# A change to a kernel

A Trainium2 kernel in Tile for eight cores. Each change is traced through the code before it is run; then its result is given, and at the end why.

## The inputs

From the reference program:

~~~python
kernel_name = 'mk_seq_preln_d1_jaxref_r8_80a1b8'
~~~

The reference program's inputs, by name, type and shape, before any split over the cores:

~~~text
L0_attn_x: bfloat16 [8, 512, 128]
L0_attn_Wq: bfloat16 [128, 128]
L0_attn_bq: bfloat16 [128]
L0_attn_Wk: bfloat16 [128, 128]
L0_attn_bk: bfloat16 [128]
L0_attn_Wv: bfloat16 [128, 128]
L0_attn_bv: bfloat16 [128]
L0_attn_Wo: bfloat16 [128, 128]
L0_attn_bo: bfloat16 [128]
L0_ffn_Wr: bfloat16 [8, 128]
L0_ffn_br: bfloat16 [8]
L0_ffn_W1: bfloat16 [8, 512, 128]
L0_ffn_b1: bfloat16 [8, 512]
L0_ffn_W2: bfloat16 [8, 128, 512]
L0_ffn_b2: bfloat16 [8, 128]
L0_ffn_gamma: bfloat16 [128]
L0_ffn_beta: bfloat16 [128]
~~~

## The kernel

This version passes the check below.

~~~python
import contextlib
import ml_dtypes
import numpy as np
import concourse.bass as bass
import concourse.tile as tile
from concourse import mybir
F32 = mybir.dt.float32
BF = mybir.dt.bfloat16
I32 = mybir.dt.int32
U32 = mybir.dt.uint32
ALU = mybir.AluOpType
AF = mybir.ActivationFunctionType
AX = mybir.AxisListType
ET = mybir.EngineType
PSUM = bass.MemoryType.PSUM
SCALE = float(1.0 / np.sqrt(8.0))
EPS = 1e-5
SAFE = 60.0
UNSCALED = (8,8,8,4)
def input_shard_spec():
    m = ("core_a", "core_b", "hbm")
    return {
        "L0_attn_x": (m, None, None),
        "L0_ffn_W1": (m, None, None),
        "L0_ffn_W2": (m, None, None),
        "L0_ffn_b1": (m, None),
    }
class Plan:
    CAPS = {"s": 3, "o": 3, "v": 2, "y": 2, "x": 8}
    QUEUES = ("PE", "ACT", "DVE", "POOL")
    def __init__(self, slots):
        self.slots, self.tasks, self.held = slots, [], {}
    def add(self, eng, dur, fn, deps=(), prio=0, cat=None, nb=1, slot=None):
        engs = (eng,) if isinstance(eng, str) else eng
        durs = (dur,) if isinstance(dur, (int, float)) else dur
        t = dict(engs=engs, durs=durs, fn=fn, deps=list(deps), prio=prio, cat=cat, nb=nb, slot=slot, users=[], fin=None, eng=None, n=len(self.tasks))
        self.tasks.append(t)
        return t
    @staticmethod
    def lat(a, b):
        if a == b:
            return 0 if a == "PE" else 130
        return 200 if a == "PE" else 180 if b == "PE" else 140
    def released(self, holder, k=0):
        if holder is None:
            return 0
        users = holder["users"][k:k + 1] if holder["cat"] == "s" else holder["users"]
        if holder["fin"] is None or any(u["fin"] is None for u in users):
            return None
        return max([holder["fin"]] + [u["fin"] + 180 for u in users])
    def run(self):
        free = dict.fromkeys(self.QUEUES, 0)
        slots = {c: [] for c in self.slots}
        banks = [(self.held.get(i), 0) for i in range(8)]
        todo = list(self.tasks)
        while todo:
            best = None
            for t in todo:
                if any(d["fin"] is None for d in t["deps"]):
                    continue
                at, pick = 0, []
                if t["slot"]:
                    h = slots[t["slot"]]
                    if len(h) >= self.slots[t["slot"]]:
                        at = self.released(h[-self.slots[t["slot"]]])
                        if at is None:
                            continue
                if t["cat"]:
                    known = sorted((r, i) for i, r in enumerate(self.released(*b) for b in banks) if r is not None)
                    if len(known) < t["nb"]:
                        continue
                    pick = [i for _, i in known[:t["nb"]]]
                    at = max(at, known[t["nb"] - 1][0])
                    mine = [self.released(*b) for b in banks if b[0] and b[0]["cat"] == t["cat"]]
                    cap = self.CAPS[t["cat"]]
                    if t["cat"] == "s" and t["prio"] < -3 + 30 * 0.001:
                        cap = 5
                    if t["cat"] == "o":
                        nxt = next((o for o in todo if o["cat"] == "s"), None)
                        cap = 6 if nxt is None else 3
                    over = len(mine) + t["nb"] - cap
                    if over > 0:
                        rel = sorted(r for r in mine if r is not None)
                        if len(rel) < over:
                            continue
                        at = max(at, rel[over - 1])
                opt = None
                for e, d in zip(t["engs"], t["durs"]):
                    es = self.QUEUES if e == "ALL" else () if e == "NET" else (e,)
                    b = max([at] + [free[x] for x in es] + [w["fin"] + self.lat(w["eng"], e) for w in t["deps"]])
                    if opt is None or b + d < opt[1]:
                        opt = (b, b + d, e, es)
                key = (opt[0], t["prio"], t["n"])
                if best is None or key < best[0]:
                    best = (key, t, opt, pick)
            assert best is not None, [t["n"] for t in todo]
            _, t, (b, f, e, es), pick = best
            t["start"], t["fin"], t["eng"], t["banks"] = b, f, e, pick
            for x in es:
                free[x] = f
            for k, i in enumerate(pick):
                banks[i] = (t, k)
            if t["slot"]:
                slots[t["slot"]].append(t)
            todo.remove(t)
        for t in sorted(self.tasks, key=lambda t: (t["start"], t["n"])):
            t["fn"](t)
def kernel(tc, ins, outs):
    nc = tc.nc
    out = outs[0]
    I = {k[3:]: v for k, v in ins.items()}
    x = I["attn_x"]
    V, G, A, T = nc.vector, nc.gpsimd, nc.scalar, nc.tensor
    tab = np.zeros((128, 280), np.float32)
    tab[:, 0:128] = np.eye(128)
    for p in range(128):
        tab[p, 128 + 8 * (p // 8):128 + 8 * (p // 8) + 8] = 1.0
        tab[p, 256 + p // 8] = 1.0
        tab[p, 272:280] = np.arange(8)
    tab_d = nc.inline_tensor(tab, name="tabd")
    idb_d = nc.inline_tensor(np.eye(128).astype(ml_dtypes.bfloat16), name="idbd")
    with contextlib.ExitStack() as st:
        cp = st.enter_context(tc.tile_pool(name="const", bufs=1))
        wk = st.enter_context(tc.tile_pool(name="work", bufs=4))
        wk3 = st.enter_context(tc.tile_pool(name="work3", bufs=4))
        wp = st.enter_context(tc.tile_pool(name="wprob", bufs=8))
        bank = st.enter_context(tc.tile_pool(name="bank", bufs=1, space=PSUM))
        B = [bank.tile([128, 512], F32, name=f"bank{i}") for i in range(8)]
        def view(i, shape=(128, 512), dt=F32):
            n = int(np.prod(shape[1:]))
            ap = B[i][:].bitcast(BF)[:, 0:n] if dt == BF else B[i][:, 0:n]
            return ap.rearrange("p (a b) -> p a b", b=shape[2]) if len(shape) == 3 else ap
        x_sb = cp.tile([128, 4, 128], BF, name="x_sb")
        nc.sync.dma_start(out=x_sb[:, 0:2, :], in_=x[0, 0:256, :].rearrange("(p c) d -> p c d", p=128))
        nc.scalar.dma_start(out=x_sb[:, 2:4, :], in_=x[0, 256:512, :].rearrange("(c p) d -> p c d", p=128))
        identb = cp.tile([128, 128], BF, name="identb")
        nc.sync.dma_start(out=identb[:], in_=idb_d[:, :])
        wsm = cp.tile([128, 4, 128], BF, name="wsm")
        nc.sync.dma_start(out=wsm[:, 1, :], in_=I["attn_Wk"][:, :])
        nc.scalar.dma_start(out=wsm[:, 0, :], in_=I["attn_Wq"][:, :])
        A.preload_act_table_set("natural_log_exp_and_others")
        bqk = cp.tile([128, 2], BF, name="bqk")
        nc.gpsimd.dma_start(out=bqk[:, 1:2], in_=I["attn_bk"][:].rearrange("(p o) -> p o", o=1))
        nc.gpsimd.dma_start(out=bqk[:, 0:1], in_=I["attn_bq"][:].rearrange("(p o) -> p o", o=1))
        nc.sync.dma_start(out=wsm[:, 2, :], in_=I["attn_Wv"][:, :])
        cst = cp.tile([128, 280], F32, name="cst")
        nc.sync.dma_start(out=cst[:], in_=tab_d[:, :])
        W1s = cp.tile([128, 4, 128], BF, name="W1s")
        nc.sync.dma_start(out=W1s[:], in_=I["ffn_W1"][0].rearrange("(fi p) d -> p fi d", p=128))
        W2s = cp.tile([128, 512], BF, name="W2s")
        nc.sync.dma_start(out=W2s[:], in_=I["ffn_W2"][0])
        def bcast(name, ap, n):
            t = cp.tile([128, n], BF, name=name)
            nc.sync.dma_start(out=t[:], in_=ap.partition_broadcast(128))
            return t
        bvB = bcast("bvB", I["attn_bv"][:], 128)
        b1r = cp.tile([4, 128], BF, name="b1r")
        nc.sync.dma_start(out=b1r[:], in_=I["ffn_b1"][0].rearrange("(fi p) -> fi p", p=128))
        nc.sync.dma_start(out=wsm[:, 3, :], in_=I["attn_Wo"][:, :])
        wr = cp.tile([8, 128], BF, name="wr")
        nc.sync.dma_start(out=wr[:], in_=I["ffn_Wr"][:, :])
        br = cp.tile([8, 1], BF, name="br")
        nc.sync.dma_start(out=br[:], in_=I["ffn_br"][:].rearrange("(p o) -> p o", o=1))
        boB = bcast("boB", I["attn_bo"][:], 128)
        b2p = cp.tile([128, 128], BF, name="b2p")
        G.memset(b2p[:], 0.0)
        nc.sync.dma_start(out=b2p[0:8, :], in_=I["ffn_b2"][:, :])
        gammaB = bcast("gammaB", I["ffn_gamma"][:], 128)
        betaB = bcast("betaB", I["ffn_beta"][:], 128)
        identf = cst[:, 0:128]
        hmask = cst[:, 256:272]
        iota8 = cst[:, 272:280]
        warm = cp.tile([128, 512], BF, name="warm")
        V.memset(warm[:], 0.0)
        epst = cp.tile([128, 1], F32, name="epst")
        G.memset(epst[:], EPS)
        onesb = cp.tile([128, 128], BF, name="onesb")
        G.memset(onesb[:], 1.0)
        Va = cp.tile([128, 4, 16, 9], BF, name="Va")
        G.memset(Va[:], 1.0)
        mhalf = cp.tile([128, 1], F32, name="mhalf")
        G.memset(mhalf[:], -0.5)
        econst = cp.tile([128, 1], F32, name="econst")
        G.memset(econst[:], float(np.e))
        xas, rbps = [], []
        for i in range(4):
            t = cp.tile([128, 128], F32, name=f"xa{i}")
            G.memset(t[:, 127:128], 1.0)
            xas.append(t)
            t = cp.tile([128, 128], BF, name=f"rbp{i}")
            G.memset(t[:], 0.0)
            rbps.append(t)
        aslow = cp.tile([128, 4, 16, 8], BF, name="aslow")
        G.memset(aslow[:], 0.0)
        Kzs = [cp.tile([128, 512], BF, name=f"Kz{h}") for h in range(16)]
        ybufs = [cp.tile([128, 128], BF, name=f"yb{c}") for c in range(4)]
        everys = [cp.tile([64, 8, 256] if c > 1 else [128, 8, 128], BF, name=f"every{c}") for c in range(4)]
        wown = [cp.tile([128, 512], BF, name=f"wown{i}") for i in range(2)]
        W1T = cp.tile([128, 8, 512], BF, name="W1T")
        W2T = cp.tile([128, 8, 512], BF, name="W2T")
        cc = st.enter_context(tc.collective(replica_groups=[list(range(8))], shared_outs=[W1T[:], W2T[:]] + [e[:] for e in everys], sems=6))
        def share(i, dst, src, pairs=False):
            if pairs:
                cc.remote_dma_broadcast_einops(dst, src, remote_sem=cc.sems[i], repeat="R (p t) f -> S p R (t f)", sizes={"t": 2})
            else:
                cc.remote_dma_broadcast_einops(dst, src, remote_sem=cc.sems[i], repeat="R p f -> S p R f")
            cc.wait_inc(cc.sems[i], 16, acquire=[dst])
        st1 = cp.tile([128, 4, 6], F32, name="st1")
        mv1 = cp.tile([128, 4, 2], F32, name="mv1")
        rs1 = cp.tile([128, 4], F32, name="rs1")
        xn = cp.tile([128, 4, 128], BF, name="xn")
        bqkf = cp.tile([128, 2], F32, name="bqkf")
        G.tensor_copy(out=bqkf[:], in_=bqk[:])
        WT = cp.tile([128, 4, 128], BF, name="WT")
        xnT = cp.tile([128, 512], BF, name="xnT")
        KT = cp.tile([128, 512], BF, name="KT")
        QT = cp.tile([128, 512], BF, name="QT")
        with tc.manual_schedule(engines={ET.PE, ET.DVE, ET.Activation}):
            pd = view(7)
            for _ in range(7):
                T.matmul(pd, lhsT=warm[:, 0:128], rhs=warm[:], start=True, stop=True)
            for a in range(2):
                cs = slice(2 * a, 2 * a + 2)
                for c in (2 * a, 2 * a + 1):
                    V.bn_stats(out=st1[:, c, :], in_=x_sb[:, c, :])
                for c in (2 * a, 2 * a + 1):
                    V.bn_aggr(out=mv1[:, c, :], in_=st1[:, c, :])
                A.activation(rs1[:, cs], mv1[:, cs, 1], AF.Ln, bias=epst[:])
                A.activation(rs1[:, cs], rs1[:, cs], AF.Exp, scale=-0.5)
            pw = view(0, (128, 2, 128), BF)
            for i in range(2):
                T.transpose(pw[:, i, :], wsm[:, i, :], identb[:])
            A.copy(WT[:, 0:2, :], pw)
            pxs = []
            for a in range(2):
                px = view(1 + a, (128, 256), BF)
                pxs.append(px)
                for c in (2 * a, 2 * a + 1):
                    V.tensor_scalar(out=xn[:, c, :], in0=x_sb[:, c, :], scalar1=mv1[:, c, 0:1], scalar2=rs1[:, c:c + 1], op0=ALU.subtract, op1=ALU.mult)
                    T.transpose(px[:, 128 * (c % 2):128 * (c % 2) + 128], xn[:, c, :], identb[:])
            for a in range(2):
                V.tensor_copy(out=xnT[:, 256 * a:256 * a + 256], in_=pxs[a])
            pk = [view(i, (128, 256)) for i in (3, 5)]
            pq = [view(i, (128, 256)) for i in (4, 6)]
            for a in range(2):
                for o, i in ((pk, 1), (pq, 0)):
                    T.matmul(o[a], lhsT=WT[:, i, :], rhs=xnT[:, 256 * a:256 * a + 256], start=True, stop=True)
        W1p = cp.tile([128, 4, 128], BF, name="W1p")
        WrT = cp.tile([128, 8], F32, name="WrT")
        blkb = cp.tile([128, 128], BF, name="blkb")
        qsq = cp.tile([128, 2, 512], BF, name="qsq")
        unsafe_i = cp.tile([128, 1], I32, name="unsafe_i")
        xb = cp.tile([128, 4, 128], F32, name="xb")
        nmx = cp.tile([128, 2], F32, name="nmx")
        wrp = cp.tile([8, 128], F32, name="wrp")
        wrf = cp.tile([8, 128], F32, name="wrf")
        sfl = cp.tile([128, 1], BF, name="sfl")
        def slow(t):
            fl = nc.values_load(unsafe_i[0:1, 0:1], min_val=0, max_val=1, skip_runtime_bounds_check_because="0/1 flag")
            with tc.If(fl != 0):
                with tc.For_i(0, 16, 1) as h:
                    Ks = wk.tile([128, 512], BF, name="sKz")
                    V.tensor_scalar(out=Ks[:], in0=KT[:], scalar1=hmask[:, bass.ds(h, 1)], scalar2=None, op0=ALU.mult)
                    for c in range(4):
                        s = view(t["banks"][0])
                        T.matmul(s[:], lhsT=QT[:, c * 128:(c + 1) * 128], rhs=Ks[:], start=True, stop=True)
                        m = wk.tile([128, 1], F32, name="sm")
                        V.reduce_max(out=m[:], in_=s[:], axis=AX.X)
                        nm = wk.tile([128, 1], F32, name="snm")
                        V.tensor_scalar(out=nm[:], in0=m[:], scalar1=-SCALE, scalar2=None, op0=ALU.mult)
                        Ps = wk.tile([128, 512], BF, name="sP")
                        A.activation(Ps[:], s[:], AF.Exp, scale=SCALE, bias=nm[:])
                        pt = view(t["banks"][1], (128, 4, 128), BF)
                        for kt in range(4):
                            T.transpose(pt[:, kt, :], Ps[:, kt * 128:(kt + 1) * 128], identb[:])
                        PT = wk.tile([128, 4, 128], BF, name="sPT")
                        V.tensor_copy(out=PT[:], in_=pt[:])
                        o = view(t["banks"][2], (128, 9))
                        for kt in range(4):
                            T.matmul(o[:], lhsT=PT[:, kt, :], rhs=Va[:, kt, bass.ds(h, 1), :].rearrange("p o k -> p (o k)"), start=(kt == 0), stop=(kt == 3))
                        r = wk.tile([128, 1], F32, name="sr")
                        V.reciprocal(r[:], o[:, 8:9])
                        V.tensor_scalar(out=aslow[:, c, bass.ds(h, 1), :].rearrange("p o k -> p (o k)"), in0=o[:, 0:8], scalar1=r[:], scalar2=None, op0=ALU.mult)
        plan = Plan({"P": 8, "hs": 4})
        add = plan.add
        downs = []
        EITHER, RELU, WCP = ("DVE", "ACT"), (600, 480), (335, 480)
        H = {}
        def ps(key, t, shape=(128, 512), dt=F32):
            H[key] = view(t["banks"][0], shape, dt)
            return H[key]
        Qz = [cp.tile([128, 128], BF, name=f"Qz{h}") for h in range(16)]
        kts, qts = [], []
        for a in range(2):
            kts.append(add("ACT", 358, lambda _, a=a: A.activation(KT[:, 256 * a:256 * a + 256], pk[a], AF.Identity, bias=bqkf[:, 1:2]), prio=-9))
            if a == 0:
                qz = [add("DVE", 260, lambda _: V.tensor_scalar(out=Qz[0][:], in0=pq[0][:, 0:128], scalar1=bqkf[:, 0:1], scalar2=hmask[:, 0:1], op0=ALU.add, op1=ALU.mult), prio=-9)]
            qts.append(add("DVE", 393, lambda _, a=a: V.tensor_scalar(out=QT[:, 256 * a:256 * a + 256], in0=pq[a], scalar1=bqkf[:, 0:1], scalar2=None, op0=ALU.add), prio=(-8.9, 0.5)[a]))
            plan.held[3 + 2 * a] = dict(cat=None, fin=0, users=kts[-1:])
            plan.held[4 + 2 * a] = dict(cat=None, fin=0, users=([] if a else qz) + qts[-1:])
        t_kt, t_qt = kts[1], qts[1]
        for h in range(1, 16):
            qz.append(add("DVE", 160, lambda _, h=h: V.tensor_scalar(out=Qz[h][:], in0=QT[:, 0:128], scalar1=hmask[:, h:h + 1], scalar2=None, op0=ALU.mult), [qts[0]], prio=-1 + h * 0.4))
        masks = [add("DVE", 265, lambda _, h=h: V.tensor_scalar(out=Kzs[h][:], in0=KT[:], scalar1=hmask[:, h:h + 1], scalar2=None, op0=ALU.mult), [t_kt, qz[15]], prio=3 + h * 0.1) for h in range(16)]
        def f_pvv(t):
            pvv = ps("pvv", t, (128, 4, 128))
            for c in range(4):
                T.matmul(pvv[:, c, :], lhsT=xnT[:, c * 128:(c + 1) * 128], rhs=WT[:, 2, :], start=True, stop=True)
        def f_va(_):
            V.tensor_tensor(out=Va[:, :, :, 0:8], in0=H["pvv"][:].rearrange("p c (h e) -> p c h e", e=8),
                            in1=bvB[:].rearrange("p (h e) -> p h e", e=8).unsqueeze(1).to_broadcast([128, 4, 16, 8]), op=ALU.add)
        def f_pw2(i):
            return lambda t: T.transpose(ps("pw%d" % i, t, (128, 128), BF), wsm[:, i, :], identb[:])
        wo_here = add("NET", 800, lambda _: None)
        t_wt = {}
        for i in (2, 3):
            t = add("PE", 66, f_pw2(i), [wo_here] if i == 3 else [], prio=1 if i == 2 else 3, cat="o")
            t_wt[i] = add("DVE", 131, lambda _, i=i: V.tensor_copy(out=WT[:, i, :], in_=H["pw%d" % i]), [t], prio=0.1 if i == 2 else 3)
            t["users"] = [t_wt[i]]
        t_pvv = add("PE", 264, f_pvv, [t_wt[2]], prio=1, cat="o")
        t_va = add("DVE", 602, f_va, [t_pvv], prio=0.5)
        t_pvv["users"] = [t_va]
        def f_w1p(_):
            G.tensor_tensor(out=W1p[:, :, 0:127], in0=W1s[:, :, 0:127], in1=W1s[:, :, 127:128].to_broadcast([128, 4, 127]), op=ALU.subtract)
        def f_pb1(t):
            pb1 = ps("pb1", t, (128, 4), BF)
            T.transpose(pb1[:], b1r[:], identb[0:4, 0:4])
        def f_tr(i):
            def f(t):
                p = ps("pt%d" % i, t, (128, 4, 128), BF)
                for j in range(4):
                    T.transpose(p[:, j, :], W1p[:, j, :] if i == 0 else W2s[:, 128 * j:128 * j + 128], identb[:])
            return f
        def cpy(t, out, in_):
            if t["eng"] == "DVE":
                V.tensor_copy(out=out, in_=in_)
            else:
                A.copy(out, in_)
        t_w1p = add("POOL", 1105, f_w1p, prio=1)
        t_xb = add("POOL", 990, lambda _: G.tensor_tensor(out=xb[:], in0=x_sb[:], in1=boB[:].unsqueeze(1).to_broadcast([128, 4, 128]), op=ALU.add), prio=9)
        t_pb1 = add("PE", 13, f_pb1, prio=2, cat="o")
        t_pb1c = add("DVE", 70, lambda _: V.tensor_copy(out=W1p[:, :, 127], in_=H["pb1"][:]), [t_pb1], prio=2)
        t_pb1["users"] = [t_pb1c]
        for i in (1, 0):
            t = add("PE", 264, f_tr(i), [t_w1p, t_pb1c] if i == 0 else [], prio=2, cat="o")
            t_tr = t
            t2 = add(EITHER, WCP, lambda t, i=i: cpy(t, wown[i][:], H["pt%d" % i][:].rearrange("p i f -> p (i f)")), [t], prio=2)
            t["users"] = [t2]
            H["wtr", i] = t_tr
            t_sh = add("POOL", 150, lambda _, i=i: share(i, (W1T if i == 0 else W2T)[:], wown[i][:]), [t2], prio=0)
            H["sh", i] = add("NET", 5500, lambda _: None, [t_sh])
        t_bk = add("POOL", 230, lambda _: G.tensor_copy(out=blkb[:], in_=cst[:, 128:256]), prio=3)
        rm = []
        for i in range(2):
            t_q = add("POOL", 1107, lambda _, i=i: G.tensor_tensor(out=qsq[:, i, :], in0=(QT, KT)[i][:], in1=(QT, KT)[i][:], op=ALU.mult), prio=3)
            t_pn = add("PE", 264, lambda t, i=i: T.matmul(ps(("pn", i), t)[:], lhsT=blkb[:], rhs=qsq[:, i, :], start=True, stop=True), [t_bk, t_q], prio=3, cat="o")
            t_rm = add("DVE", 600, lambda _, i=i: V.reduce_max(out=nmx[:, i:i + 1], in_=H["pn", i][:], axis=AX.X), [t_pn], prio=3)
            t_pn["users"] = [t_rm]
            rm.append(t_rm)
        t = add("DVE", 70, lambda _: V.tensor_tensor(out=nmx[:, 0:1], in0=nmx[:, 0:1], in1=nmx[:, 1:2], op=ALU.mult), rm, prio=3)
        t = add("DVE", 70, lambda _: V.tensor_scalar(out=sfl[:], in0=nmx[:, 0:1], scalar1=(SAFE / SCALE) ** 2, scalar2=None, op0=ALU.is_le), [t], prio=3)
        t_pf = add("PE", 13, lambda t: T.matmul(ps("pf", t)[:, 0:1], lhsT=onesb[:], rhs=sfl[:], start=True, stop=True), [t], prio=3, cat="o")
        t_uns = add("DVE", 66, lambda _: V.tensor_scalar(out=unsafe_i[:], in0=H["pf"][:, 0:1], scalar1=127.5, scalar2=None, op0=ALU.is_lt), [t_pf], prio=3)
        t_pf["users"] = [t_uns]
        def f_wr(_):
            G.tensor_copy(out=wrf[:], in_=wr[:])
            G.tensor_scalar(out=wrp[:, 0:127], in0=wrf[:, 0:127], scalar1=wrf[:, 127:128], scalar2=None, op0=ALU.subtract)
            G.tensor_copy(out=wrp[:, 127:128], in_=br[:])
        t_wr = add("POOL", 1200, f_wr, prio=4)
        t_pwr = add("PE", 13, lambda t: T.transpose(ps("pwr", t, (128, 8))[:], wrp[:], identf[0:8, 0:8]), [t_wr], prio=4, cat="o")
        t_wrT = add("DVE", 73, lambda _: V.tensor_copy(out=WrT[:], in_=H["pwr"][:]), [t_pwr], prio=4)
        t_pwr["users"] = [t_wrT]
        def f_score(c, h):
            def f(t):
                s = ps(("sc", c, h), t, (128, 4, 128))
                for kt in range(4):
                    T.matmul(s[:, kt, :], lhsT=(Kzs[h] if c else KT)[:, kt * 128:(kt + 1) * 128], rhs=QT[:, c * 128:(c + 1) * 128] if c else Qz[h][:], start=True, stop=True)
            return f
        def f_exp(c, h):
            def f(_):
                P = H["P", c, h] = wp.tile([128, 4, 128], BF, name="P")
                A.activation(P[:], H["sc", c, h][:], AF.Exp, scale=SCALE)
            return f
        def f_pv(c, h):
            def f(t):
                if h == 0:
                    ps(("pv", c), t, (128, 16, 9))
                for kt in range(4):
                    T.matmul(H["pv", c][:, h, :], lhsT=H["P", c, h][:, kt, :], rhs=Va[:, kt, h, :], start=(kt == 0), stop=(kt == 3))
            return f
        def chain(c, last):
            N = {}
            p0 = 1 + c * 0.01
            def tile_(n, shape, dt=F32, pool=wk):
                N[n] = pool.tile(list(shape), dt, name=n)
                return N[n]
            def dve(dur, fn, deps, prio=p0):
                return add("DVE", dur, lambda _: fn(), deps, prio)
            pvt = H["t_pv", c]
            t_rec = dve(165, lambda: V.reciprocal(tile_("rec", (128, 16))[:], H["pv", c][:, :, 8]), [pvt])
            t_at = dve(202, lambda: V.tensor_tensor(out=tile_("at", (128, 16, 8), BF)[:], in0=H["pv", c][:, :, 0:8], in1=N["rec"][:].unsqueeze(2).to_broadcast([128, 16, 8]), op=ALU.mult), [t_rec])
            H["t_pv0", c]["users"] = [t_rec, t_at]
            t_cp = dve(202, lambda: V.copy_predicated(N["at"][:].rearrange("p h e -> p (h e)"), unsafe_i[:].to_broadcast([128, 128]), aslow[:, c].rearrange("p h e -> p (h e)")), [t_at, H["slow"]])
            def pe(dur, fn, deps, cat="o", prio=-4):
                return add("PE", dur, fn, deps, prio, cat=cat)
            t_pt = pe(66, lambda t: T.transpose(ps(("pt", c), t, (128, 128), BF)[:], N["at"][:].rearrange("p h e -> p (h e)"), identb[:]), [t_cp])
            t_aT = dve(131, lambda: V.tensor_copy(out=tile_("aT", (128, 128), BF)[:], in_=H["pt", c][:]), [t_pt])
            t_pt["users"] = [t_aT]
            t_po = pe(66, lambda t: T.matmul(ps(("po", c), t, (128, 128))[:], lhsT=N["aT"][:], rhs=WT[:, 3, :], start=True, stop=True), [t_aT, t_wt[3]])
            t_x1 = dve(202, lambda: V.tensor_tensor(out=tile_("x1", (128, 128))[:], in0=H["po", c][:], in1=xb[:, c, :], op=ALU.add), [t_po, t_xb])
            t_po["users"] = [t_x1]
            def ln(xname, pre, dep):
                t = dve(202, lambda: V.bn_stats(out=tile_(pre + "s6", (128, 6))[:], in_=N[xname][:]), [dep])
                t_mv = dve(75, lambda: V.bn_aggr(out=tile_(pre + "mv", (128, 2))[:], in_=N[pre + "s6"][:]), [t])
                if last:
                    t = add("ACT", 188, lambda _: A.activation(tile_(pre + "rt", (128, 1))[:], N[pre + "mv"][:, 1:2], AF.Ln, bias=epst[:]), [t_mv], -1)
                    t = add("ACT", 94, lambda _: A.activation(tile_(pre + "rs", (128, 1))[:], N[pre + "rt"][:], AF.Exp, scale=-0.5), [t], -1)
                else:
                    t = dve(69, lambda: V.tensor_scalar(out=tile_(pre + "rt", (128, 1))[:], in0=N[pre + "mv"][:, 1:2], scalar1=EPS, scalar2=None, op0=ALU.add), [t_mv])
                    t = add("POOL", 505, lambda _: G.tensor_tensor(out=tile_(pre + "rs", (128, 1))[:], in0=N[pre + "rt"][:], in1=mhalf[:], op=ALU.pow), [t], 0)
                return t_mv, t
            _, t_rs = ln("x1", "a", t_x1)
            xa = xas[c]
            t_xa = dve(256, lambda: V.tensor_scalar(out=xa[:, 0:127], in0=N["x1"][:, 0:127], scalar1=N["amv"][:, 0:1], scalar2=N["ars"][:], op0=ALU.subtract, op1=ALU.mult), [t_rs])
            t_xn2 = add("POOL", 763, lambda _: G.tensor_scalar(out=tile_("xn2", (128, 128))[:], in0=N["x1"][:], scalar1=N["amv"][:, 0:1], scalar2=N["ars"][:], op0=ALU.subtract, op1=ALU.mult), [t_rs], 3)
            t_x1b = add("POOL", 381, lambda _: G.tensor_tensor(out=tile_("x1b", (128, 128))[:], in0=N["x1"][:], in1=betaB[:], op=ALU.add), [t_x1], 4)
            t_pxa = pe(130, lambda t: T.transpose(ps(("pxa", c), t, (128, 128))[:], xa[:], identf), [t_xa])
            t_xaTb = dve(131, lambda: V.tensor_copy(out=tile_("xaTb", (128, 128), BF)[:], in_=H["pxa", c][:]), [t_pxa])
            t_xaT = dve(198, lambda: V.tensor_copy(out=tile_("xaT", (128, 128))[:], in_=H["pxa", c][:]), [t_xaTb])
            t_pxa["users"] = [t_xaT]
            t_pl = pe(30, lambda t: T.matmul(ps(("pl", c), t, (128, 8))[:], lhsT=N["xaT"][:], rhs=WrT[:], start=True, stop=True), [t_xaT, t_wrT])
            t_lg = dve(73, lambda: V.tensor_copy(out=tile_("lg", (128, 8))[:], in_=H["pl", c][:]), [t_pl])
            t_pl["users"] = [t_lg]
            t_mx = dve(77, lambda: V.max(out=tile_("mx", (128, 8))[:], in_=N["lg"][:]), [t_lg])
            t_nd = dve(69, lambda: V.tensor_tensor(out=tile_("nd", (128, 1))[:], in0=N["mx"][:, 1:2], in1=N["mx"][:, 0:1], op=ALU.subtract), [t_mx])
            if last:
                t_ex = add("ACT", 94, lambda _: A.activation(tile_("ex", (128, 1))[:], N["nd"][:], AF.Exp), [t_nd], -1)
            else:
                t_ex = add("POOL", 505, lambda _: G.tensor_tensor(out=tile_("ex", (128, 1))[:], in0=econst[:], in1=N["nd"][:], op=ALU.pow), [t_nd], 0)
            t_ix = dve(77, lambda: V.max_index(out=tile_("ix", (128, 8), U32)[:], in_max=N["mx"][:], in_values=N["lg"][:]), [t_mx])
            t_ixf = dve(70, lambda: V.tensor_copy(out=tile_("ixf", (128, 2))[:], in_=N["ix"][:, 0:2]), [t_ix])
            t_o1 = dve(130, lambda: V.tensor_scalar(out=tile_("o1", (128, 8))[:], in0=iota8, scalar1=N["ixf"][:, 1:2], scalar2=None, op0=ALU.is_equal), [t_ixf])
            t_od = dve(130, lambda: V.scalar_tensor_tensor(out=tile_("od", (128, 8))[:], in0=iota8, scalar=N["ixf"][:, 0:1], in1=N["o1"][:], op0=ALU.is_equal, op1=ALU.subtract), [t_o1])
            t_e1 = dve(69, lambda: V.tensor_scalar(out=tile_("e1", (128, 1))[:], in0=N["ex"][:], scalar1=1.0, scalar2=None, op0=ALU.add), [t_ex])
            t_w0 = dve(75, lambda: V.reciprocal(tile_("w0", (128, 1))[:], N["e1"][:]), [t_e1])
            rbp = rbps[c]
            t_rw = dve(130, lambda: V.scalar_tensor_tensor(out=tile_("rw", (128, 8))[:], in0=N["od"][:], scalar=N["w0"][:], in1=N["o1"][:], op0=ALU.mult, op1=ALU.add), [t_od, t_w0])
            t_rb = add("POOL", 100, lambda _: G.tensor_copy(out=rbp[:, 0:8], in_=N["rw"][:]), [t_rw], 2)
            q0 = 4 + c * 0.1
            t_prt = pe(66, lambda t: T.transpose(ps(("prt", c), t, (128, 128), BF)[:], rbp[:], identb[:]), [t_rb], prio=q0)
            t_rT = dve(131, lambda: V.tensor_copy(out=tile_("rT", (128, 128), BF)[:], in_=H["prt", c][:]), [t_prt], prio=q0)
            t_prt["users"] = [t_rT]
            npost = UNSCALED[c]
            t_z = t_xn2
            t_xr = {}
            if npost == 8:
                t_b2 = pe(66, lambda t: T.matmul(ps(("b2", c), t, (128, 128))[:], lhsT=N["rT"][:], rhs=b2p[:], start=True, stop=True), [t_rT], prio=q0)
                t_z = dve(202, lambda: V.tensor_tensor(out=tile_("z", (128, 128))[:], in0=H["b2", c][:], in1=N["xn2"][:], op=ALU.add), [t_b2, t_xn2], prio=q0)
                t_b2["users"] = [t_z]
            else:
                for a in range(npost, 8, 4):
                    es = list(range(a, min(a + 4, 8)))
                    def f_pr(t, es=es):
                        pr = ps(("pr", c, es[0]), t, (128, 4, 128))
                        for i, e in enumerate(es):
                            T.matmul(pr[:, i, :], lhsT=rbp[:, e:e + 1].to_broadcast([128, 128]), rhs=identb[:], start=True, stop=True)
                    def f_xr(es=es):
                        n = len(es)
                        xr = N["xr", es[0]] = wk.tile([128, 4, 128], BF, name=f"xr{es[0]}")
                        V.tensor_tensor(out=xr[:, 0:n, :], in0=H["pr", c, es[0]][:, 0:n, :], in1=N["xaTb"][:].unsqueeze(1).to_broadcast([128, n, 128]), op=ALU.mult)
                    t_pr = pe(67 * len(es), f_pr, [t_rb])
                    t = dve(70 + 133 * len(es), f_xr, [t_pr, t_xaTb])
                    t_pr["users"] = [t]
                    for i, e in enumerate(es):
                        t_xr[e] = (t, es[0], i)
                def f_b2(t):
                    ps(("Yp", c), t, (128, 128))
                    T.matmul(H["Yp", c][:], lhsT=N["rT"][:], rhs=b2p[:], start=True, stop=False, skip_group_check=True)
            groups = [list(range(a, min(a + 4, npost))) for a in range(0, npost, 4)]
            prev = None
            for e in range(8):
                def f_up(t, e=e):
                    hp = ps(("hp", c, e), t, (128, 4, 128))
                    for i in range(4):
                        T.matmul(hp[:, i, :], lhsT=W1T[:, e, 128 * i:128 * i + 128], rhs=N["xaTb"][:] if e < npost else N["xr", t_xr[e][1]][:, t_xr[e][2], :], start=True, stop=True)
                def f_relu(t, e=e):
                    hs = wk3.tile([128, 4, 128], BF, name="hs")
                    N["hs", e] = hs
                    if t["eng"] == "DVE":
                        V.tensor_scalar(out=hs[:], in0=H["hp", c, e][:], scalar1=0.0, scalar2=None, op0=ALU.max)
                    else:
                        A.activation(hs[:], H["hp", c, e][:], AF.Relu)
                grp = next((g for g in groups if e in g), [])
                if e == npost:
                    t_b2 = prev = pe(66, f_b2, [t_rT] + ([prev] if prev else []), "y", q0)
                def f_down(t, e=e, grp=grp):
                    if not grp:
                        for i in range(4):
                            T.matmul(H["Yp", c][:], lhsT=N["hs", e][:, i, :], rhs=W2T[:, e, 128 * i:128 * i + 128], start=False, stop=(e == 7 and i == 3), skip_group_check=True)
                        return
                    if e == grp[0]:
                        ps(("Y", c, e), t, (128, 4, 128))
                    for i in range(4):
                        T.matmul(H["Y", c, grp[0]][:, e - grp[0], :], lhsT=N["hs", e][:, i, :], rhs=W2T[:, e, 128 * i:128 * i + 128], start=(i == 0), stop=(i == 3))
                back = [downs[-4]] if len(downs) >= 4 else []
                t_up = pe(270, f_up, [t_xr[e][0] if e in t_xr else t_xaTb, H["sh", 0]] + back, "o", q0 + 0.01 * e + 0.005)
                t_re = add(EITHER, RELU, f_relu, [t_up], 2 + q0 + 0.01 * e, slot="hs")
                t_up["users"] = [t_re]
                t_dn = add("PE", 270, f_down, [t_re, H["sh", 1]] + ([prev] if prev else []), q0 + 0.01 * e, cat="y" if grp and e == grp[0] else None)
                t_re["users"] = [t_dn]
                downs.append(t_dn)
                prev = t_dn
                if grp and e == grp[0]:
                    t_own = t_dn
                if grp and e == grp[-1]:
                    for g in grp:
                        t_z = dve(263, lambda g=g, k=grp[0]: V.scalar_tensor_tensor(out=N["z"][:] if "z" in N else tile_("z", (128, 128))[:], in0=H["Y", c, k][:, g - k, :], scalar=N["rw"][:, g:g + 1], in1=N["xn2" if g == 0 and npost < 8 else "z"][:], op0=ALU.mult, op1=ALU.add), [t_dn, t_z, t_rw], prio=q0 - 2)
                        t_own["users"].append(t_z)
            if npost < 8:
                t_z = dve(202, lambda: V.tensor_tensor(out=N["z"][:] if npost else tile_("z", (128, 128))[:], in0=H["Yp", c][:], in1=N["z" if npost else "xn2"][:], op=ALU.add), [prev, t_z])
                t_b2["users"] = [t_z]
            t_mv, t_rs = ln("z", "b", t_z)
            t_zc = dve(263, lambda: V.scalar_tensor_tensor(out=tile_("zc", (128, 128))[:], in0=N["z"][:], scalar=N["bmv"][:, 0:1], in1=gammaB[:], op0=ALU.subtract, op1=ALU.mult), [t_mv])
            t_y = dve(263, lambda: V.scalar_tensor_tensor(out=ybufs[c][:], in0=N["zc"][:], scalar=N["brs"][:], in1=N["x1b"][:], op0=ALU.mult, op1=ALU.add), [t_zc, t_rs, t_x1b])
            def f_out(_):
                share(2 + c, everys[c][:], ybufs[c][:], c > 1)
                if c > 1:
                    dst = out[:, 128 * c:128 * c + 128, :].rearrange("b (p t) d -> p b (t d)", t=2)
                else:
                    dst = out[:, 0:256, :].rearrange("b (p c) d -> c p b d", c=2)[c]
                nc.sync.dma_start(out=dst, in_=everys[c][:])
            add("POOL", 150, f_out, [t_y], 0)
        H["slow"] = add("ALL", 1000, slow, [t_uns], prio=-9, cat="x", nb=3)
        for c in range(4):
            prev_pv = None
            for h in range(16):
                u = 16 * c + h
                t_s = add("PE", 270, f_score(c, h), [masks[h] if c else qz[h], t_kt, t_qt][:3 if c else 2] + ([t_s] if u else []), prio=-3 + u * 0.001, cat="s")
                t_e = add("ACT", 480, f_exp(c, h), [t_s] + [H["slow"]] * (u == 16), prio=-2 + u * 0.001, slot="P")
                t_s["users"].append(t_e)
                if u == 0:
                    for i in range(2):
                        H["wtr", i]["deps"].append(t_s)
                t_v = add("PE", 102, f_pv(c, h), [t_e, t_va] + ([prev_pv] if prev_pv else []), prio=0.5, cat="v" if h == 0 else None)
                t_e["users"] = [t_v]
                if h == 0:
                    H["t_pv0", c] = t_v
                prev_pv = t_v
                if u == 12:
                    H["t_pv6"] = t_v
            H["t_pv", c] = prev_pv
        H["slow"]["deps"].append(H["t_pv6"])
        for c in range(4):
            chain(c, c == 3)
        with tc.manual_schedule(engines={ET.PE, ET.DVE, ET.Activation, ET.Pool}):
            plan.run()
~~~

## The check

Each version is built for the chip and then run in the instruction-level simulator with its race detector on. The run must end, and the outputs must be finite and agree with the reference within bounds. A version can fail by a data race, a semaphore race, a deadlock, NaN or inf, wrong values, a read of memory that it has not written, or a refusal by the build. The simulator fills memory that was never written with NaN and refuses most reads of bytes that still belong to an earlier tile. Tile gives a tile its slot at its first write; tiles of one tag take their slots in the order in which the code first writes them, while other ready work may be reordered; a deadlock over slots is found when the kernel is built.

## Change 1, to the kernel above

~~~diff
--- before.py
+++ after.py
@@ -301,7 +301,7 @@
         t_kt, t_qt = kts[1], qts[1]
         for h in range(1, 16):
             qz.append(add("DVE", 160, lambda _, h=h: V.tensor_scalar(out=Qz[h][:], in0=QT[:, 0:128], scalar1=hmask[:, h:h + 1], scalar2=None, op0=ALU.mult), [qts[0]], prio=-1 + h * 0.4))
-        masks = [add("DVE", 265, lambda _, h=h: V.tensor_scalar(out=Kzs[h][:], in0=KT[:], scalar1=hmask[:, h:h + 1], scalar2=None, op0=ALU.mult), [t_kt, qz[15]], prio=3 + h * 0.1) for h in range(16)]
+        masks = [add("POOL" if h >= 16 else "DVE", 1105 if h >= 16 else 265, lambda _, h=h: (G if h >= 16 else V).tensor_scalar(out=Kzs[h][:], in0=KT[:], scalar1=hmask[:, h:h + 1], scalar2=None, op0=ALU.mult), [t_kt, qz[15]], prio=3 + h * 0.1) for h in range(16)]
         def f_pvv(t):
             pvv = ps("pvv", t, (128, 4, 128))
             for c in range(4):
@@ -349,18 +349,18 @@
             H["wtr", i] = t_tr
             t_sh = add("POOL", 150, lambda _, i=i: share(i, (W1T if i == 0 else W2T)[:], wown[i][:]), [t2], prio=0)
             H["sh", i] = add("NET", 5500, lambda _: None, [t_sh])
-        t_bk = add("POOL", 230, lambda _: G.tensor_copy(out=blkb[:], in_=cst[:, 128:256]), prio=3)
+        t_bk = add("POOL", 230, lambda _: G.tensor_copy(out=blkb[:], in_=cst[:, 128:256]), prio=-2)
         rm = []
         for i in range(2):
-            t_q = add("POOL", 1107, lambda _, i=i: G.tensor_tensor(out=qsq[:, i, :], in0=(QT, KT)[i][:], in1=(QT, KT)[i][:], op=ALU.mult), prio=3)
-            t_pn = add("PE", 264, lambda t, i=i: T.matmul(ps(("pn", i), t)[:], lhsT=blkb[:], rhs=qsq[:, i, :], start=True, stop=True), [t_bk, t_q], prio=3, cat="o")
-            t_rm = add("DVE", 600, lambda _, i=i: V.reduce_max(out=nmx[:, i:i + 1], in_=H["pn", i][:], axis=AX.X), [t_pn], prio=3)
+            t_q = add("POOL", 1107, lambda _, i=i: G.tensor_tensor(out=qsq[:, i, :], in0=(QT, KT)[i][:], in1=(QT, KT)[i][:], op=ALU.mult), [(t_qt, t_kt)[i]], prio=-2)
+            t_pn = add("PE", 264, lambda t, i=i: T.matmul(ps(("pn", i), t)[:], lhsT=blkb[:], rhs=qsq[:, i, :], start=True, stop=True), [t_bk, t_q], prio=-2, cat="o")
+            t_rm = add("DVE", 600, lambda _, i=i: V.reduce_max(out=nmx[:, i:i + 1], in_=H["pn", i][:], axis=AX.X), [t_pn], prio=-2)
             t_pn["users"] = [t_rm]
             rm.append(t_rm)
-        t = add("DVE", 70, lambda _: V.tensor_tensor(out=nmx[:, 0:1], in0=nmx[:, 0:1], in1=nmx[:, 1:2], op=ALU.mult), rm, prio=3)
-        t = add("DVE", 70, lambda _: V.tensor_scalar(out=sfl[:], in0=nmx[:, 0:1], scalar1=(SAFE / SCALE) ** 2, scalar2=None, op0=ALU.is_le), [t], prio=3)
-        t_pf = add("PE", 13, lambda t: T.matmul(ps("pf", t)[:, 0:1], lhsT=onesb[:], rhs=sfl[:], start=True, stop=True), [t], prio=3, cat="o")
-        t_uns = add("DVE", 66, lambda _: V.tensor_scalar(out=unsafe_i[:], in0=H["pf"][:, 0:1], scalar1=127.5, scalar2=None, op0=ALU.is_lt), [t_pf], prio=3)
+        t = add("DVE", 70, lambda _: V.tensor_tensor(out=nmx[:, 0:1], in0=nmx[:, 0:1], in1=nmx[:, 1:2], op=ALU.mult), rm, prio=-2)
+        t = add("DVE", 70, lambda _: V.tensor_scalar(out=sfl[:], in0=nmx[:, 0:1], scalar1=(SAFE / SCALE) ** 2, scalar2=None, op0=ALU.is_le), [t], prio=-2)
+        t_pf = add("PE", 13, lambda t: T.matmul(ps("pf", t)[:, 0:1], lhsT=onesb[:], rhs=sfl[:], start=True, stop=True), [t], prio=-2, cat="o")
+        t_uns = add("DVE", 66, lambda _: V.tensor_scalar(out=unsafe_i[:], in0=H["pf"][:, 0:1], scalar1=127.5, scalar2=None, op0=ALU.is_lt), [t_pf], prio=-2)
         t_pf["users"] = [t_uns]
         def f_wr(_):
             G.tensor_copy(out=wrf[:], in_=wr[:])
~~~

### Trace

1. Hunks in order.
   - `masks`: engine, duration and function become conditional on `h >= 16`; it touches `Kzs[0..15]`.
   - `t_bk`: prio 3 becomes -2; it writes `blkb`.
   - `t_q`: prio -2 and a new dependency `[(t_qt, t_kt)[i]]`; it writes `qsq[:, i, :]`.
   - `t_pn`, `t_rm`, the two `nmx`/`sfl` steps, `t_pf`, `t_uns`: prio only. They use `nmx`, `sfl`, `unsafe_i` and PSUM banks of category "o".
   - No shape, tag, semaphore index or byte count changes.

2. `masks`. The comprehension runs `for h in range(16)`, so h is 0 to 15. At h=0, 7 and 15, `h >= 16` is false: engine "DVE", duration 265, function `V.tensor_scalar`. The hunk is dead code; `Kzs` is written as before.

3. Names. Does `(t_qt, t_kt)[i]` exist when evaluated? `t_kt, t_qt = kts[1], qts[1]` stands above it. The index matches `(QT, KT)[i]`: i=0 gives QT with `t_qt`, i=1 gives KT with `t_kt`.

4. Does `t_qt` cover all of QT? It writes columns 256:512; `qts[0]` writes 0:256 on DVE at prio -8.9 with no dependency, against 0.5 for `qts[1]`. Both are always eligible, so `qts[0]` is picked first. For KT, both halves have prio -9 on ACT and the tie falls to `t["n"]`, so `kts[0]` comes first. Functions are emitted in `sorted(self.tasks, key=lambda t: (t["start"], t["n"]))`, so both writers precede `t_q` in program order and Tile makes the waits. Had the dependency not been added, prio -2 could have emitted the square at time 0, before its writers. The added dependency closes that.

5. `t_bk` now starts at 0 on POOL, ahead of `t_w1p` (prio 1). It reads `cst[:, 128:256]`, whose writer is `nc.sync.dma_start(out=cst[:], in_=tab_d[:, :])`, emitted far above. Can POOL, in order, block that DMA? The sync queue holds a later DMA into `b2p` that waits for `G.memset(b2p[:], 0.0)`, but the `cst` DMA is ahead of it and waits for no POOL instruction. No cycle arises.

6. POOL by hand.
   - `t_bk` 0–230, `t_w1p` 230–1335.
   - KT: two 358 ACT steps, done at 716; +140 gives 856. So `t_q` for i=1 runs about 1335–2442.
   - QT: Qz[0] to 260, `qts[0]` to 653, the `WT[:, 2, :]` copy to about 784, Qz[1..3] to about 1264, then `qts[1]` to about 1657. So `t_q` for i=0 runs about 2442–3549.
   - The reversed order is harmless: `qsq[:, 0]` and `qsq[:, 1]` are separate, and `nmx` columns 0 and 1 are separate. Their product depends on both through `rm`.
   - Shares, `t_wr` and `t_xb` follow. `share` uses `cc.sems[i]` by fixed i, and every core runs the same order, so no counter is shared newly.

7. PSUM. Each `t_pn` takes one "o" bank; `t_pn["users"] = [t_rm]` and `t_pf["users"] = [t_uns]` still hold the bank until the reader finishes. `released` returns None while a user is unfinished, so a bank cannot be handed on early. Matmuls there use `start=True`, so no stale accumulation is picked up. The bank is a whole 2 KiB per holder, and Tile orders accesses across engines on it.

8. Does the earlier `t_uns` move `slow` into a harmful place? `H["slow"]["deps"].append(H["t_pv6"])` also ties it to u=12. With `t_uns` near 5300 and exp 12 near 7400, u=12 decides. `slow` reads KT, QT, Va: `t_pv6` follows `t_va` through its dependencies, and `t_uns` now follows `t_qt` and `t_kt` explicitly. `aslow` is memset before the plan. `unsafe_i` is written by `t_uns` before `values_load`.

9. Could the plan hit `assert best is not None`? Scores of u≥16 can hold up to 5 "s" banks (`cap = 5` below u=30) while exp 16 waits for `slow`, which needs `nb=3`. The other three banks: the "v" bank of c=0 is released by `t_rec` and `t_at`, neither of which needs `slow`; "o" holders before `slow` are weight and norm tasks whose users need only DVE or ACT. So three banks become known.

10. P slots: only u==16 waits for `slow`, so exps 17 onward may run ahead; eight of them before exp 16 would block, since pv 17 waits for pv 16. That needs `slow` to slip about 8×480 = 3840 past the normal slot of exp 16, near 8900. `slow` has prio -9 and wins ties but can be leapfrogged by queues with earlier starts. DVE work before it ends somewhat past 10,000 (masks 16×265 = 4240, Qz 15×160, `t_va` 602 among it), and POOL is finished near 6000. A slip of 3840 is not supported by these sums. The change also pulls `t_uns` earlier, which lowers this risk. The estimate is by hand, so a residue stays.

11. Tiles: `wk` tags get one tile per chain, four chains, `bufs=4`; P and hs remain governed by `slot="P"` and `slot="hs"`. No slot count changes. The values are unchanged: `SAFE` comparison, squares and maximum are the same arithmetic.

12. Operands: `G.tensor_tensor` on `qsq` reads SBUF only, and `t_rm` reads PSUM on VectorE, with one PSUM input. The Trainium skill's PSUM page bars GpSimd from PSUM, and none is put there.

13. Weighing. No certain fault was found. The riskiest new access is the promoted `qsq` read of QT and KT, closed by `[(t_qt, t_kt)[i]]` with emission by start time. The remaining doubt is a list-scheduling dead end around `slow`. The forecast is that the version passes.

Verdict before the run: it passes the check (chance of passing: 90 in 100).

### Result

The version passed the check.

## Why change 1 passed

A near version read memory that it had not written, or went out of bounds:

~~~text
concourse.bass_interp.WorkerFailure: Worker process crashed during simulation: 1 (exit code 1), 2 (exit code 1), 3 (exit code 1), 4 (exit code 1), 5 (exit code 1), 6 (exit code 1), 7 (exit code 1), 8 (exit code 1)
Worker 1 raised RuntimeError: Attempt to read data for sbuf tensor QT_224 (id: 72) accessed memory that's uninitialized
(The other workers' errors are in this exception's `raised`, and on stderr.)
~~~

From that version to this one:

~~~diff
--- before.py
+++ after.py
@@ -353,5 +353,5 @@
         rm = []
         for i in range(2):
-            t_q = add("POOL", 1107, lambda _, i=i: G.tensor_tensor(out=qsq[:, i, :], in0=(QT, KT)[i][:], in1=(QT, KT)[i][:], op=ALU.mult), prio=-2)
+            t_q = add("POOL", 1107, lambda _, i=i: G.tensor_tensor(out=qsq[:, i, :], in0=(QT, KT)[i][:], in1=(QT, KT)[i][:], op=ALU.mult), [(t_qt, t_kt)[i]], prio=-2)
             t_pn = add("PE", 264, lambda t, i=i: T.matmul(ps(("pn", i), t)[:], lhsT=blkb[:], rhs=qsq[:, i, :], start=True, stop=True), [t_bk, t_q], prio=-2, cat="o")
             t_rm = add("DVE", 600, lambda _, i=i: V.reduce_max(out=nmx[:, i:i + 1], in_=H["pn", i][:], axis=AX.X), [t_pn], prio=-2)
~~~

The place that could most easily have broken is the promoted `t_q`. `plan.run()` emits functions in the order `sorted(self.tasks, key=lambda t: (t["start"], t["n"]))`, and the plan's order comes from `deps`, queue times and latencies, bank and slot releases, `prio` and `t["n"]`, never from the buffers that a task's function reads. With `prio=-2` and no dependency, `t_q` can start right after `t_bk` on an idle POOL, before any task that writes QT. Tile derives its waits from the order in which the instructions are written, so a read written ahead of its writer gets no wait for it.

The near version shows this: its only differing line lacks the dependency, and its run reports `sbuf tensor QT_224` as uninitialized. Of the two squares which that line makes, only i=0 reads QT. This version adds `[(t_qt, t_kt)[i]]`, so `t_q` starts after `qts[1]` or `kts[1]` ends. The first halves, `qts[0]` and `kts[0]`, precede them on the same queue by prio or by `t["n"]`.

The rule comes from the code's scheduler and the message. In the passing kernel before the change the same undeclared read stood at `prio=3`, behind `t_w1p` on POOL, so its start fell late by timing alone.

The `masks` edit is inert, since `h >= 16` is never true in `range(16)`.

On a chip. No chip run of this version is shown, and a pass in the simulator leaves that open.

The trace in hindsight. The forecast was right. Step 4 decided it: it named the read ahead of its writers and the dependency that stops it; the near version's message confirms that. One detail there is loose: "emitted the square at time 0" overstates. `t_bk` has the same prio, start 0 and a smaller `n`, so it goes first and the square would start at 230, still before `qts[0]` starts at 260, and emission goes by start. The times in steps 6, 8 and 10 are hand estimates of the plan, not run. Step 8's 5300 for `t_uns` is low: with the waits of `lat`, the chain from 3549 ends no earlier than 5652, which is still before exp 12, so its conclusion stands. Step 11's count of one `wk` tile per chain leaves out the `wk` tiles of `slow`, which the change does not touch. The pass settles the doubt of steps 9 and 10: neither `assert best is not None` nor a deadlock over slots stopped the build.

To carry over. When a task's priority is raised in a plan that emits by computed start time, check that every buffer it reads and a task of the plan writes has its last writer among its `deps`, directly or through other tasks; a late priority may have been the only thing placing the read after the write.
